# A change to a kernel

A Trainium2 kernel in raw Bass. Each change is traced through the code before it is run; then its result is given, and at the end why.

## The inputs

From the reference program:

~~~python
kernel_name = 'mk_adj_preln_d2_adj_512_130db9'
_drawn_inputs = setup_inputs
def setup_inputs(seed: int = 0):
    np.random.seed(seed)
    _w = jnp.asarray
    def _rec_inputs():
        import jax
        import jax.numpy as jnp
        _gk = jax.random.key(seed)
        x = 7.22e-05 + 1 * jax.random.normal(jax.random.fold_in(_gk, 1), (64, 256, 512), jnp.float32)
        _a = jax.random.bernoulli(jax.random.fold_in(_gk, 2), 0.125, (64, 256, 256))
        _a = jnp.logical_or(_a, jnp.swapaxes(_a, -1, -2))
        _a = jnp.logical_or(_a, jnp.eye(256, dtype=bool))
        _af = _a.astype(jnp.float32)
        _af = _af * jax.random.uniform(jax.random.fold_in(_gk, 3), (64, 256, 256), jnp.float32, 0.05, 1)
        adj = _af
        return x, adj
    x, adj = _rec_inputs()
    def _L0_gnn_setup():
        import jax, jax.numpy as jnp
        import numpy as np
        B, N, D = (8, 2048, 512)
        key = jax.random.key(seed)
        ks = jax.random.split(key, 8)
        scale = 0.5 / np.sqrt(D)
        x = jax.random.normal(ks[0], (B, N, D), dtype=jnp.float32)
        adj = jax.random.uniform(ks[1], (B, N, N), dtype=jnp.float32)
        Wq_w = jax.random.normal(ks[2], (D, D), dtype=jnp.float32) * scale
        Wk_w = jax.random.normal(ks[3], (D, D), dtype=jnp.float32) * scale
        Wv_w = jax.random.normal(ks[4], (D, D), dtype=jnp.float32) * scale
        Wq_b = jnp.zeros((D,), dtype=jnp.float32)
        Wk_b = jnp.zeros((D,), dtype=jnp.float32)
        Wv_b = jnp.zeros((D,), dtype=jnp.float32)
        return {'x': x, 'adj': adj, 'Wq_w': Wq_w, 'Wq_b': Wq_b, 'Wk_w': Wk_w, 'Wk_b': Wk_b, 'Wv_w': Wv_w, 'Wv_b': Wv_b}
    _L0_gnn_all = _L0_gnn_setup()
    _L0_gnn_in = {k: v for k, v in _L0_gnn_all.items() if k in ('Wq_w', 'Wq_b', 'Wk_w', 'Wk_b', 'Wv_w', 'Wv_b', )}
    del _L0_gnn_all
    def _L1_gnn_setup():
        import jax, jax.numpy as jnp
        import numpy as np
        EPS = 1e-06
        key = jax.random.key(seed)
        k1, k2, k3 = jax.random.split(key, 3)
        B, N, F, O = (8, 4096, 512, 512)
        x = jax.random.normal(k1, (B, N, F), dtype=jnp.float32)
        adj = jax.random.uniform(k2, (B, N, N), dtype=jnp.float32)
        W = jax.random.normal(k3, (O, 2 * F), dtype=jnp.float32) * (1.0 / np.sqrt(2 * F))
        return {'x': x, 'adj': adj, 'W': W}
    _L1_gnn_all = _L1_gnn_setup()
    _L1_gnn_in = {k: v for k, v in _L1_gnn_all.items() if k in ('W', )}
    del _L1_gnn_all
    return {
        "x": x,
        "adj": adj,
        "L0_gnn_Wq_w": _L0_gnn_in["Wq_w"],
        "L0_gnn_Wq_b": _L0_gnn_in["Wq_b"],
        "L0_gnn_Wk_w": _L0_gnn_in["Wk_w"],
        "L0_gnn_Wk_b": _L0_gnn_in["Wk_b"],
        "L0_gnn_Wv_w": _L0_gnn_in["Wv_w"],
        "L0_gnn_Wv_b": _L0_gnn_in["Wv_b"],
        "L1_gnn_W": _L1_gnn_in["W"],
    }
def setup_inputs(seed=0):
    import zlib
    import numpy as np
    out = dict(_drawn_inputs(seed))
    spreads = {'L0_gnn_Wq_b': (0.0, 0.1), 'L0_gnn_Wk_b': (0.0, 0.1), 'L0_gnn_Wv_b': (0.0, 0.1)}
    factors = {}
    for name, (base, spread) in spreads.items():
        noise = np.random.default_rng([zlib.crc32(name.encode()), seed]).standard_normal(out[name].shape)
        drawn = base * np.exp(spread * noise) if base else spread * noise
        out[name] = jnp.asarray(drawn.astype(out[name].dtype))
    for name, factor in factors.items():
        out[name] = (out[name] * factor).astype(out[name].dtype)
    return out
~~~

## The kernel

This version passes the check below. Parts that the changes do not touch are left out, as marked.

~~~python
from contextlib import ExitStack
import concourse.bass as bass
from concourse import mybir
F32 = mybir.dt.float32
F32R = mybir.dt.float32r
I32 = mybir.dt.int32
ALU = mybir.AluOpType
ACT = mybir.ActivationFunctionType
AX_X = mybir.AxisListType.X
P = 128
LN_EPS = 1e-5
DEG_EPS = 1e-6
Q = 32
A11, A12, S1, S3, S2, A22, S4 = range(1, 8)
B11, B21, T3, T1, T2, T4, B22 = range(1, 8)
PRODUCTS = (A11, A12, S1, S2, S3, A22, S4)
WEIGHTS = (B11, B21, T1, T2, T3, T4, B22)
ROUNDS = 2
# ... lines 19 to 25 stand in the diff
    return ROUNDS * p + r + 1
def gnn_layers(nc, x, x_t, adj, adj_t, wq, bq, wk, bk, wv_t, bv, w1_t, out):
    graphs, nodes, dim = x.shape
    G = 2
    PAIRS = graphs // G
    NT = nodes // P
    T = G * NT
    DT = dim // P
# ... lines 34 to 41 left out
    t_d = nc.dram_tensor("t_store", (2, P, DT, dim), F32, kind="Internal").ap()
    with ExitStack() as ctx:
        def sb(name, shape, dt=F32):
            return ctx.enter_context(nc.sbuf_tensor(name, shape, dt))
        def sem(name):
            return ctx.enter_context(nc.semaphore(name))
        n_h, n_l = sb("n_h", [P, DT, dim], F32R), sb("n_l", [P, DT, dim], F32R)
        wv_h, wv_l = sb("wv_h", [P, DT, dim], F32R), sb("wv_l", [P, DT, dim], F32R)
        mix_h = {m: sb(f"mix{m}_h", [P, 2, dim], F32R) for m in (B11, B21, T3, T4, B22)}
        mix_l = {m: sb(f"mix{m}_l", [P, 2, dim], F32R) for m in (B11, B21, T3, T4, B22)}
        mix_h[T1], mix_l[T1] = n_h[:, 0:2, :], n_l[:, 0:2, :]
        mix_h[T2], mix_l[T2] = n_h[:, 2:4, :], n_l[:, 2:4, :]
# ... lines 54 to 59 stand in the diff
                  S1: hT_h[:, 0, :], S2: hT_h[:, 1, :], S3: hT_h[:, 2, :], A22: hT_h[:, 3, :]}
        part_l = {A11: g_l[:, 0, :], A12: g_l[:, 1, :], S4: g_l[:, 0, :],
                  S1: hT_l[:, 0, :], S2: hT_l[:, 1, :], S3: hT_l[:, 2, :], A22: hT_l[:, 3, :]}
        kz_h, kz_l = sb("kz_h", [P, 4, 512], F32R), sb("kz_l", [P, 4, 512], F32R)
        v_h, v_l = sb("v_h", [P, T, dim], F32R), sb("v_l", [P, T, dim], F32R)
        w_h, w_l = sb("w_h", [P, G, NT, nodes], F32R), sb("w_l", [P, G, NT, nodes], F32R)
        at_h, at_l = sb("at_h", [P, T, nodes], F32R), sb("at_l", [P, T, nodes], F32R)
        x_in = sb("x_in", [P, T, dim])
        xb = sb("xb", [P, T, dim])
        x1 = sb("x1", [P, T, dim])
# ... lines 70 to 84 stand in the diff
        at_w = tuple(a[:, :, :].rearrange("p t n -> p (t n)").rearrange("p (k o) -> p k o", o=dim) for a in (at_h, at_l))
        ident = sb("ident", [P, P])
        diagonal = sb("diagonal", [P, P], I32)
        ones = sb("ones", [P, 2], F32R)
        minus_half = sb("minus_half", [P, NT])
# ... lines 90 to 102 left out
        sums, sum_inv = sb("sums", [P, T]), sb("sum_inv", [P, T])
        bank = [ctx.enter_context(nc.psum_tensor(f"bank{b}", [P, 512], F32)) for b in range(8)]
# ... lines 105 to 107 left out
        consts, ident_zero, ident_done = sem("consts"), sem("ident_zero"), sem("ident_done")
        diagonal_done = sem("diagonal_done")
# ... lines 110 to 116 stand in the diff
        b22_high, b22_split = sem("b22_high"), sem("b22_split")
        x_loaded, adj_loaded, adjT_loaded = sem("x_loaded"), sem("adj_loaded"), sem("adjT_loaded")
        h_turned, g_turned = sem("h_turned"), sem("g_turned")
        h_stored, g_stored = [sem(f"h_stored{g}") for g in range(G)], [sem(f"g_stored{g}") for g in range(G)]
        h_moved, g_moved = [sem(f"h_moved{g}") for g in range(G)], [sem(f"g_moved{g}") for g in range(G)]
# ... lines 122 to 127 left out
        h_done = [sem(f"h_done{n}") for n in range(2)]
        key_bias_done, xb_done = sem("key_bias_done"), sem("xb_done")
        deg_done = sem("deg_done")
        first_psum, first_high, first_split = sem("first_psum"), sem("first_high"), sem("first_split")
        hT_high, hT_split = sem("hT_high"), sem("hT_split")
        combined, part_high, part_split = sem("combined"), sem("part_high"), sem("part_split")
        at_high, at_split = sem("at_high"), sem("at_split")
        kp_psum, kp_high, kp_split = sem("kp_psum"), sem("kp_high"), sem("kp_split")
        v_psum, v_high, v_split = sem("v_psum"), sem("v_high"), sem("v_split")
        p_psum, z_summed = sem("p_psum"), sem("z_summed")
        p0_copied, u2_copied, u3_copied = sem("p0_copied"), sem("u2_copied"), sem("u3_copied")
        ha1_done, ha0_done = sem("ha1_done"), sem("ha0_done")
# ... lines 140 to 145 stand in the diff
        def steps(engine, first_step, step, last_step, final_step):
            first_step()
# ... lines 148 to 152 left out
        def is_first(i):
            return isinstance(i, int) and i == 1
# ... lines 155 to 169 left out
        def split_w(engine, i, g):
            engine.wait_ge(w_high, G * i + g + 1)
            engine.tensor_tensor(w_l[:, g], w[:, g], w_h[:, g].bitcast(F32), ALU.subtract).then_inc(w_split, 1)
        block = ctx.enter_context(nc.Block())
        @block.sync
        def _(sp):
            def load_x(i):
                sp.dma_start(x_in[:, :, :], x_d[i]).then_inc(x_loaded, 16)
            def load_adjT(i):
                sp.dma_start(adjT[:, :, :], adjT_d[i]).then_inc(adjT_loaded, 16)
# ... lines 180 to 211 stand in the diff
                sp.dma_start(adj_in, adj_d[i]).then_inc(adj_loaded, 16)
            def store_out(j, src):
# ... lines 214 to 225 left out
            sp.dma_start(bv_b[:, :], bv.rearrange("(a d) -> a d", a=1).to_broadcast([P, dim])).then_inc(bv_loaded, 16)
# ... lines 227 to 233 left out
            sp.dma_start(x1[:, :, :], w1_t[0:dim].rearrange("(t p) o -> p t o", p=P)).then_inc(wh_loaded, 16)
            sp.wait_ge(xb_done, T)
            load_x(1)
            def first_step():
                store_blocks(0, 0, h_turned, NT, h_stored)
                store_t(0, T1)
                sp.wait_ge(h_stored[0], 16)
                load_turned(0, 0, h_moved)
                store_blocks(0, 1, h_turned, T, h_stored)
                sp.wait_ge(h_stored[1], 16)
# ... lines 244 to 247 left out
                sp.dma_start(n_d[0], n_h[:, :, :].bitcast(F32)).then_inc(n_stored, 16)
                sp.dma_start(n_d[1], n_l[:, :, :].bitcast(F32)).then_inc(n_stored, 16)
                sp.wait_ge(at_split, 1)
# ... lines 251 to 269 stand in the diff
                load_adjT(i + 1)
# ... lines 271 to 277 stand in the diff
                store_out(i - 1, x_in)
            steps(sp, first_step, step, last_step, final_step)
# ... lines 280 to 282 left out
        def _(pool):
# ... lines 284 to 290 left out
            pool.tensor_scalar(diagonal[:, :], ident[:, :], -1.0, None, ALU.mult).then_inc(diagonal_done, 1)
            def scale_and_shift(n, i, g):
                tiles = slice(NT * g, NT * g + NT)
                pool.wait_ge(moments_done[n], 2 * (G * i + g + 1))
# ... lines 295 to 310 left out
            def low_part(j, m):
                pool.wait_ge(part_high, 7 * j + m)
                pool.tensor_tensor(part_blocks(part_l[m]), part_source(j, m), part_blocks(part_h[m]).bitcast(F32),
                                   ALU.subtract).then_inc(part_split, 1)
# ... lines 315 to 359 left out
            def step(i):
# ... lines 361 to 363 left out
                scale_and_shift(0, i + 1, 0)
# ... lines 365 to 374 stand in the diff
                low_at(i)
# ... lines 376 to 398 left out
        def _(pe):
            def product(dst, terms, start=True, stop=True, more=False):
                for n, (lh, ll, rh, rl) in enumerate(terms):
# ... lines 402 to 404 left out
                    mm = pe.matmul(dst, ll, rh, start=False, stop=last, skip_group_check=more)
                return mm
            def turn_first(dt):
# ... lines 408 to 411 left out
                for t in range(T):
                    mm = pe.transpose(bank[TR_BANK + dt % 2][:, t * P:(t + 1) * P], h[:, t, dt * P:(dt + 1) * P], ident[:, :])
                mm.then_inc(first_psum, 1)
            for o in range(DT):
                pe.wait_ge(wqk_loaded[o], 32)
                for t in range(DT):
                    mm = pe.matmul(bank[t][:, :], xb[:, o, t * P:(t + 1) * P], x1[:, o, :],
# ... lines 419 to 427 left out
            pe.matmul(bank[5][:, :], ones_f, wb_parts[:, 0, :], start=True, stop=True).then_inc(setup_psum, 1)
# ... lines 429 to 432 left out
            pe.matmul(bank[4][:, DT:DT + 1], ones_f, sums[:, 0:1], start=True, stop=True).then_inc(setup_psum, 1)
            pe.wait_ge(n_split, DT)
            def kp(i, dt):
                cols = slice(dt * P, (dt + 1) * P)
                product(bank[KP_BANK[dt]][:, :],
                        [(n_h[:, c, cols], n_l[:, c, cols], hT_h[:, c, :], hT_l[:, c, :]) for c in range(DT)]
                        ).then_inc(kp_psum, 1)
# ... lines 440 to 444 left out
            def all_kp(i):
                pe.wait_ge(hT_split, T * i)
# ... lines 447 to 457 stand in the diff
                for kt in range(NT):
                    keys = slice(g * nodes + kt * P, g * nodes + (kt + 1) * P)
                    dst = bank[SCORE_BANK[g]][:, kt * nodes:(kt + 1) * nodes]
# ... lines 461 to 467 left out
                    else:
                        mm = product(dst, terms)
                mm.then_inc(score_psum, 1)
            def v(i, t):
                if t >= 2:
                    pe.wait_ge(exp_done, NT * (G * i + t - 1))
                rows = slice(t * P, (t + 1) * P)
                product(bank[V_BANK[t]][:, :], [(hT_h[:, c, rows], hT_l[:, c, rows], wv_h[:, c, :], wv_l[:, c, :])
# ... lines 476 to 488 stand in the diff
                if qt == 0:
                    pe.wait_ge(v_split, T * i + NT * (g + 1))
                    pe.wait_ge(w_split, G * i + g + 1)
                cols = slice(qt * P, (qt + 1) * P)
# ... lines 493 to 495 left out
            def strassen(j, p, r):
                part, weight = PRODUCTS[p], WEIGHTS[p]
                dst = {0: X_BANK, 1: Y_BANK, 2: Z_BANK, 3: X_BANK, 4: X_BANK, 5: X_BANK, 6: Z_BANK}[p][r]
                rows = [slice(c * ROUNDS * P + r * P, c * ROUNDS * P + (r + 1) * P) for c in range(2)]
                product(bank[dst][:, :],
                        [(part_h[part][:, rows[c]], part_l[part][:, rows[c]], mix_h[weight][:, c, :], mix_l[weight][:, c, :])
                         for c in range(2)], start=p < 3, more=p in (3, 4, 5, 6)).then_inc(p_psum, 1)
# ... lines 503 to 533 left out
            def step(i):
                j = i - 1
                layer0(i)
                pe.wait_ge(part_split, 7 * j + A11)
# ... lines 538 to 542 left out
                pe.wait_ge(part_split, 7 * j + A12)
# ... lines 544 to 555 stand in the diff
                strassen(j, 3, 1)
                pe.wait_ge(at_split, j + 1)
                pe.wait_ge(z_split, T * j + NT)
                pe.wait_ge(v_split, T * (i + 1))
                az(j, 0, AZ_BANK[0])
                pe.wait_ge(u2_copied, ROUNDS * j + 1)
                strassen(j, 4, 0)
# ... lines 563 to 568 stand in the diff
                pe.wait_ge(u3_copied, ROUNDS * j + 1)
                strassen(j, 5, 0)
                pe.wait_ge(u3_copied, ROUNDS * j + 2)
                strassen(j, 5, 1)
                pe.wait_ge(part_split, 7 * j + S4)
                pe.wait_ge(ha1_done, ROUNDS * j + 1)
                strassen(j, 6, 0)
                pe.wait_ge(ha1_done, ROUNDS * j + 2)
                strassen(j, 6, 1)
# ... lines 578 to 586 stand in the diff
                pe.wait_ge(y_done, T * j + 2)
                av(i, 2, AV_BANK[2])
                pe.wait_ge(y_done, T * j + 3)
                av(i, 3, AV_BANK[3])
            def last_step(i):
# ... lines 592 to 597 left out
                pe.wait_ge(part_split, 7 * j + A11)
                strassen(j, 0, 0)
                strassen(j, 0, 1)
                pe.wait_ge(part_split, 7 * j + A12)
                pe.wait_ge(x1_done, T * i + 1)
                strassen(j, 1, 0)
# ... lines 604 to 615 stand in the diff
                strassen(j, 3, 1)
                pe.wait_ge(at_split, j + 1)
                pe.wait_ge(z_split, T * j + NT)
                pe.wait_ge(x1_done, T * (i + 1))
                az(j, 0, LAST_AZ_BANK[0])
                pe.wait_ge(u2_copied, ROUNDS * j + 1)
                strassen(j, 4, 0)
                pe.wait_ge(u2_copied, ROUNDS * j + 2)
                strassen(j, 4, 1)
                az(j, 1, LAST_AZ_BANK[1])
                pe.wait_ge(part_split, 7 * j + A22)
                pe.wait_ge(u3_copied, ROUNDS * j + 1)
                strassen(j, 5, 0)
                pe.wait_ge(u3_copied, ROUNDS * j + 2)
                strassen(j, 5, 1)
                pe.wait_ge(part_split, 7 * j + S4)
                pe.wait_ge(ha1_done, ROUNDS * j + 1)
                strassen(j, 6, 0)
                pe.wait_ge(ha1_done, ROUNDS * j + 2)
# ... lines 635 to 681 left out
        def _(act):
# ... lines 683 to 694 left out
            def high_mix(m):
                dst = at_w[0] if m in (T1, T2) else mix_h[m][:, :, :]
# ... lines 697 to 707 left out
            def high_kp(i, dt):
                act.wait_ge(kp_psum, DT * i + dt + 1)
                nc.scalar.activation(kz_h[:, dt, :], bank[KP_BANK[dt]][:, :], ACT.Identity,
                                     bias=kp_bias[:, dt:dt + 1]).then_inc(kp_high, 1)
            def exp(i, g):
                act.wait_ge(score_psum, G * i + g + 1)
# ... lines 714 to 716 left out
            def high_v(i, t):
                high(v_h[:, t, :], bank[V_BANK[t]][:, :], v_psum, T * i + t + 1, v_high)
            def high_w(i, g):
                act.wait_ge(w_done, G * i + g + 1)
                nc.scalar.activation(w_h[:, g], w[:, g], ACT.Copy).then_inc(w_high, 1)
# ... lines 722 to 728 stand in the diff
                nc.scalar.activation(ha1[r], bank[X_BANK[r]][:, :], ACT.Copy).then_inc(u3_copied, 1)
            def copy_u2(j, r):
                act.wait_ge(p_psum, PER_PAIR * j + products_done(3, r))
                nc.scalar.activation(u2[r], bank[X_BANK[r]][:, :], ACT.Copy).then_inc(u2_copied, 1)
            def high_z(j, t):
                g, r = divmod(t, NT)
                if g == 0:
                    high(kz_h[:, t, :], z_sum[r], z_summed, ROUNDS * j + r + 1, z_high)
                else:
                    high(kz_h[:, t, :], bank[X_BANK[r]][:, :], p_psum, PER_PAIR * j + products_done(5, r), z_high)
# ... lines 739 to 774 left out
            def layer0(i):
# ... lines 776 to 795 left out
                act.wait_ge(g_moved[0], 64 * (j + 1))
# ... lines 797 to 800 left out
            def step(i):
                j = i - 1
                layer0(i)
                act.wait_ge(g_turned, T * (j + 1))
# ... lines 805 to 809 left out
                act.wait_ge(combined, 4 * j + 1)
                high_part(j, S1)
                act.wait_ge(combined, 4 * j + 2)
# ... lines 813 to 832 stand in the diff
                high_z(j, 2)
                high_z(j, 3)
                act.wait_ge(p_psum, PER_PAIR * j + products_done(5, 1))
# ... lines 836 to 840 left out
            def last_step(i):
# ... lines 842 to 844 left out
                act.wait_ge(z_split, T * j)
                high_v(i, 2)
                high_v(i, 3)
                act.wait_ge(combined, 4 * j + 1)
                high_part(j, S1)
                act.wait_ge(combined, 4 * j + 2)
                high_part(j, S3)
                act.wait_ge(combined, 4 * j + 3)
                high_part(j, S2)
# ... lines 854 to 865 stand in the diff
                copy_u2(j, 1)
                act.wait_ge(w_split, G * (i + 1))
# ... lines 868 to 871 left out
            def final_step(i):
                j = i - 1
                act.wait_ge(p_psum, PER_PAIR * j)
                act.wait_ge(g_moved[0], 64 * (j + 1))
# ... lines 876 to 878 left out
                act.wait_ge(combined, 4 * j + 1)
                high_part(j, S1)
                act.wait_ge(combined, 4 * j + 2)
# ... lines 882 to 887 left out
                act.wait_ge(combined, 4 * j + 3)
                high_part(j, S2)
                high_z(j, 0)
# ... lines 891 to 896 stand in the diff
                act.wait_ge(y_done, T * j)
                copy_u3(j, 0)
                copy_u3(j, 1)
                high_z(j, 2)
# ... lines 901 to 903 left out
        def _(dve):
            def low(dst, src, high_part, high_done, count, done):
# ... lines 906 to 923 stand in the diff
                nc.vector.bn_stats(stats[n][:, t, :], src[:, t, :]).then_inc(stats_done[n], 1)
            def moments(n, i, g):
                tiles = slice(NT * g, NT * g + NT)
                dve.wait_ge(stats_done[n], T * i + NT * (g + 1))
                nc.vector.tensor_tensor(mean_sum[n][:, tiles], stats[n][:, tiles, 1], stats[n][:, tiles, 4],
                                        ALU.add).then_inc(moments_done[n], 1)
# ... lines 930 to 932 left out
                nc.vector.tensor_scalar(var_eps[n][:, tiles], mean_var[n][:, tiles, 1], LN_EPS, None,
                                        ALU.add).then_inc(moments_done[n], 1)
            def layer0_stats(i, g):
                dve.wait_ge(x_loaded, 16 * (i + 1))
                for t in range(NT * g, NT * (g + 1)):
                    tile_stats(0, x_in, t)
                moments(0, i, g)
            def degrees(i):
                dve.wait_ge(adj_loaded, 16 * (i + 1))
                nc.vector.tensor_reduce(deg[:, :], adj_last if is_last(i) else adj_in, AX_X, ALU.add).then_inc(deg_done, 1)
                dve.wait_ge(deg_done, 3 * i + 1)
                nc.vector.tensor_scalar(deg[:, :], deg[:, :], DEG_EPS, None, ALU.max).then_inc(deg_done, 1)
                dve.wait_ge(deg_done, 3 * i + 2)
                nc.vector.reciprocal(deg_inv[:, :], deg[:, :]).then_inc(deg_done, 1)
# ... lines 947 to 991 left out
            def weigh(i, g):
                if g == 0:
                    dve.wait_ge(adjT_loaded, 16 * (i + 1))
                dve.wait_ge(exp_done, T * i + NT * (g + 1))
                nc.vector.tensor_tensor(w[:, g], w[:, g], adjT[:, NT * g:NT * (g + 1), :], ALU.mult).then_inc(w_done, 1)
            def low_v(i, t):
                low(v_l[:, t, :], bank[V_BANK[t]][:, :], v_h[:, t, :], v_high, T * i + t + 1, v_split)
# ... lines 999 to 1006 left out
            def combine_s2(j):
                dve.wait_ge(part_split, 7 * j + S1)
                combine(staged(j), staged(j), quarter(0, 0), ALU.subtract)
# ... lines 1010 to 1026 left out
            def layer1_result(j, t, az_bank, place):
                g, r = divmod(t, NT)
                dve.wait_ge(az_psum, T * j + t + 1)
                if t == 0:
                    dve.wait_ge(part_split, 7 * j + S4)
                else:
                    dve.wait_ge(x2_done, T * j + t)
                dve.wait_ge(*((ha0_done, ROUNDS * j + r + 1) if g == 0 else (ha1_done, ROUNDS * j + r + 1)))
                nc.vector.scalar_tensor_tensor(out=y[:, :], in0=bank[az_bank][:, :],
                                               scalar=deg_inv[:, t:t + 1], in1=(u2, ha1)[g][r],
                                               op0=ALU.mult, op1=ALU.add).then_inc(y_done, 1)
                dve.wait_ge(y_done, T * j + t + 1)
                nc.vector.scalar_tensor_tensor(out=place[:, t, :], in0=y[:, :], scalar=0.0, in1=place[:, t, :],
                                               op0=ALU.max, op1=ALU.add).then_inc(x2_done, 1)
            def layer0_result(i, t, av_bank, dst, free=None):
                dve.wait_ge(xb_done, T * i + t + 1)
# ... lines 1043 to 1045 left out
                nc.vector.scalar_tensor_tensor(out=dst[:, t, :], in0=bank[av_bank][:, :],
                                               scalar=sum_inv[:, t:t + 1], in1=xb[:, t, :],
                                               op0=ALU.mult, op1=ALU.add).then_inc(x1_done, 1)
# ... lines 1049 to 1058 stand in the diff
                layer1_stats(i, 0, dst)
                layer0_result(i, 1, av_banks[1], dst, free)
                layer0_result(i, 2, av_banks[2], dst, free)
                layer1_stats(i, 1, dst)
# ... lines 1063 to 1067 left out
            def first_step():
# ... lines 1069 to 1082 left out
                for g in range(G):
                    split_w(dve, 0, g)
                low_v(0, 1)
                low_v(0, 2)
# ... lines 1087 to 1093 stand in the diff
                key_bias_of(1, 3)
                dve.wait_ge(mixed, 4)
                dve.wait_ge(mix_split, T2)
                finish_layer0(0, AV_BANK, x1, None)
# ... lines 1098 to 1136 stand in the diff
                key_bias_of(i + 1, 1)
                key_bias_of(i + 1, 2)
# ... lines 1139 to 1151 stand in the diff
                j = i - 1
                layer0(i)
                weigh(i, 1)
                low_v(i, 1)
                dve.wait_ge(x2_done, T * j)
                combine_s1(j)
# ... lines 1158 to 1164 stand in the diff
                sum_z(j, 0)
# ... lines 1166 to 1177 stand in the diff
                low_z(j, 3)
                dve.wait_ge(deg_done, 3 * (j + 1))
# ... lines 1180 to 1227 left out
~~~

## The check

Each version is built for the chip and then run in the instruction-level simulator with its race detector on. The run must end, and the outputs must be finite and agree with the reference within bounds. A version can fail by a data race, a semaphore race, a deadlock, NaN or inf, wrong values, a read of memory that it has not written, or a refusal by the build. The simulator fills memory that was never written with NaN and refuses most reads of bytes that still belong to an earlier tile.

## Change 1, to the kernel above

~~~diff
--- before.py
+++ after.py
@@ -19,7 +19,7 @@
 PER_PAIR = len(PRODUCTS) * ROUNDS
 X_BANK, Y_BANK, Z_BANK = (4, 2), (5, 6), (7, 3)
 KP_BANK, V_BANK, SCORE_BANK = (5, 6, 2, 7), (3, 7, 0, 1), (0, 1)
-AZ_BANK, AV_BANK, SUM_BANK = (1, 0, 4, 2), (3, 1, 0, 4), 7
+AZ_BANK, AV_BANK, SUM_BANK = (1, 0, 4, 2), (3, 1, 0, 4), 6
 LAST_AZ_BANK, LAST_AV_BANK, LAST_SUM_BANK = (1, 0, 7, 3), (5, 3, 7, 1), 6
 TR_BANK = 6
 def products_done(p, r):
@@ -54,6 +54,7 @@
         hT_h, hT_l = sb("hT_h", [P, DT, N], F32R), sb("hT_l", [P, DT, N], F32R)
         with nc.sbuf_tensor("g_full", [P, 2, 2, N], F32) as g_full:
             wz_raw = (g_full[:, 0], g_full[:, 1])
+            z_sum = (g_full[:, 0, 0, :], g_full[:, 1, 0, :])
             u2 = (g_full[:, 0, 1, :], g_full[:, 1, 1, :])
         g_h, g_l = sb("g_h", [P, 2, N], F32R), sb("g_l", [P, 2, N], F32R)
         part_h = {A11: g_h[:, 0, :], A12: g_h[:, 1, :], S4: g_h[:, 0, :],
@@ -70,15 +71,13 @@
         h = sb("h", [P, T, dim])
         y = sb("y", [P, dim])
         adjT = sb("adjT", [P, T, nodes])
-        z_full = sb("z_full", [P, ROUNDS, dim])
-        z_sum = (z_full[:, 0], z_full[:, 1])
         w = sb("w", [P, G, NT, nodes])
         ha1 = tuple(w[:, r, :, :].rearrange("p t n -> p (t n)") for r in range(ROUNDS))
         adj_in = w[:, :, :, :].rearrange("p g t n -> p (g t) n")
         wb_parts = w[:, :, :, :].rearrange("p g t n -> p g (t n)")
-        blocks = sb("blocks", [P, Q // 8, DT, NT, Q])
+        blocks = [sb(f"blocks{g}", [P, Q // 8, DT, NT, Q]) for g in range(G)]
         turned = sb("turned", [P, G, P // Q, DT, NT, Q])
-        adj_last = blocks[:, :, :, :, :].rearrange("p j c t b -> p (j c t b)").rearrange("p (t n) -> p t n", n=nodes)
+        adj_last = blocks[0][:, :, :, :, :].rearrange("p j c t b -> p (j c t b)").rearrange("p (t n) -> p t n", n=nodes)
         turned_w = turned[:, :, :, :, :, :].rearrange("p g i c t b -> p (g i c t b)").rearrange("p (t o) -> p t o", o=dim)
         wh_raw = (x1[:, 0:2, :], x1[:, 2:4, :])
         mix_raw = {B11: wz_raw[0], B21: wz_raw[1], B22: wh_raw[1], T3: wb_parts, T1: wh_raw[0], T2: wh_raw[1], T4: wz_raw[1]}
@@ -110,7 +109,7 @@
         parts_done, setup_psum = sem("parts_done"), sem("setup_psum")
         n_high, n_split = sem("n_high"), sem("n_split")
         n_stored, n_loaded = sem("n_stored"), sem("n_loaded")
-        t_stored, t_loaded = sem("t_stored"), sem("t_loaded")
+        t_stored, t_loaded = sem("t_stored"), [sem(f"t{k + 1}_loaded") for k in range(2)]
         u_done, bias_columns_done = sem("u_done"), sem("bias_columns_done")
         wv_high, wv_split = sem("wv_high"), sem("wv_split")
         mixed, mix_high, mix_split = sem("mixed"), sem("mix_high"), sem("mix_split")
@@ -140,6 +139,7 @@
         z_high, z_split = sem("z_high"), sem("z_split")
         score_psum, exp_done = sem("score_psum"), sem("exp_done")
         w_done, w_high, w_split = sem("w_done"), sem("w_high"), sem("w_split")
+        sum_taken = sem("sum_taken")
         sum_psum, sum_inv_done = sem("sum_psum"), sem("sum_inv_done")
         av_psum, x1_done = sem("av_psum"), sem("x1_done")
         az_psum, y_done, x2_done = sem("az_psum"), sem("y_done"), sem("x2_done")
@@ -180,32 +180,34 @@
             def store_blocks(k, g, blocks_done, count, stored):
                 sp.wait_ge(blocks_done, count)
                 sp.dma_start(turned_d[k, g].rearrange("i a j n -> (i a) (j n)"),
-                             blocks[:, :, :, :, :].rearrange("p j c t b -> p (j c t b)")).then_inc(stored[g], 16)
+                             blocks[g][:, :, :, :, :].rearrange("p j c t b -> p (j c t b)")).then_inc(stored[g], 16)
             def load_turned(k, g, moved):
                 for jj in range(P // Q):
                     sp.dma_start(turned[jj * Q:(jj + 1) * Q, g].rearrange("a i c t b -> a i (c t b)"),
                                  turned_d[k, g, :, :, jj].rearrange("i a n -> a i n")).then_inc(moved[g], 16)
-            def move_g(j, with_t=True):
+            def move_g(j, between=None):
+                store_blocks(1, 0, g_turned, T * j + NT, g_stored)
+                if between is not None:
+                    between()
+                store_blocks(1, 1, g_turned, T * (j + 1), g_stored)
                 for g in range(G):
-                    store_blocks(1, g, g_turned, T * j + NT * (g + 1), g_stored)
-                    if with_t:
-                        if g == 0:
-                            sp.wait_ge(kp_psum, DT * (j + 2))
-                        load_t(g)
                     sp.wait_ge(g_stored[g], 16 * (j + 1))
                     load_turned(1, g, g_moved)
+            def parts_made(j, g):
+                sp.wait_ge(*((combined, 4 * (j + 1)) if g == 0 else (part_split, 7 * j + A22)))
             def store_t(k, done):
                 sp.wait_ge(mix_split, done)
                 sp.dma_start(t_d[0, :, 2 * k:2 * k + 2, :], at_w[0].bitcast(F32)).then_inc(t_stored, 16)
                 sp.dma_start(t_d[1, :, 2 * k:2 * k + 2, :], at_w[1].bitcast(F32)).then_inc(t_stored, 16)
             def load_t(k):
                 half = slice(2 * k, 2 * k + 2)
-                sp.dma_start(n_h[:, half, :].bitcast(F32), t_d[0, :, half, :]).then_inc(t_loaded, 16)
-                sp.dma_start(n_l[:, half, :].bitcast(F32), t_d[1, :, half, :]).then_inc(t_loaded, 16)
-            def load_n(j, p):
-                half = slice(2 * (p - 2), 2 * (p - 1))
-                sp.wait_ge(p_psum, PER_PAIR * j + products_done(p, 1))
+                sp.dma_start(n_h[:, half, :].bitcast(F32), t_d[0, :, half, :]).then_inc(t_loaded[k], 16)
+                sp.dma_start(n_l[:, half, :].bitcast(F32), t_d[1, :, half, :]).then_inc(t_loaded[k], 16)
+            def reload_n(j, k, h_blocks):
+                half = slice(2 * k, 2 * k + 2)
+                sp.wait_ge(p_psum, PER_PAIR * j + products_done(2 + k, 1))
                 sp.dma_start(n_h[:, half, :].bitcast(F32), n_d[0, :, half, :]).then_inc(n_loaded, 16)
+                sp.wait_ge(h_stored[k], h_blocks)
                 sp.dma_start(n_l[:, half, :].bitcast(F32), n_d[1, :, half, :]).then_inc(n_loaded, 16)
             def load_adj(i):
                 sp.wait_ge(w_split, G * (i + 1))
@@ -251,19 +253,22 @@
                 load_adjT(1)
             def step(i):
                 j = i - 1
-                sp.wait_ge(xb_done, T * (i + 1))
-                load_x(i + 1)
+                def next_x():
+                    sp.wait_ge(xb_done, T * (i + 1))
+                    load_x(i + 1)
+                move_g(j, next_x)
                 if is_first(i):
                     sp.wait_ge(n_stored, 32)
                     sp.wait_ge(t_stored, 64)
-                move_g(j)
+                sp.wait_ge(kp_psum, DT * (i + 1))
+                load_t(0)
+                load_t(1)
                 store_blocks(0, 0, h_turned, T * i + NT, h_stored)
-                load_n(j, 2)
-                load_n(j, 3)
                 store_blocks(0, 1, h_turned, T * (i + 1), h_stored)
-                load_turned(0, 0, h_moved)
-                sp.wait_ge(h_stored[1], 16 * (i + 1))
-                load_turned(0, 1, h_moved)
+                for g in range(G):
+                    reload_n(j, g, 16 * (i + 1))
+                    parts_made(j, g)
+                    load_turned(0, g, h_moved)
                 store_out(j, x1)
                 load_adj(i)
                 sp.wait_ge(at_split, i + 1)
@@ -271,7 +276,15 @@
             def last_step(i):
                 j = i - 1
                 move_g(j)
-                move_g(i, with_t=False)
+                sp.wait_ge(kp_psum, DT * (i + 1))
+                load_t(0)
+                load_t(1)
+                store_blocks(1, 0, g_turned, T * i + NT, g_stored)
+                store_blocks(1, 1, g_turned, T * (i + 1), g_stored)
+                for g in range(G):
+                    parts_made(j, g)
+                    sp.wait_ge(g_stored[g], 16 * (i + 1))
+                    load_turned(1, g, g_moved)
                 sp.dma_start(adj_last, adj_d[i]).then_inc(adj_loaded, 16)
                 store_out(j, x1)
             def final_step(i):
@@ -365,10 +378,8 @@
                 low_part(j, A11)
                 low_part(j, A12)
                 scale_and_shift(0, i + 1, 1)
-                low_part(j, S1)
-                low_part(j, S3)
                 split_w(pool, i, 1)
-                for m in (S2, A22, S4):
+                for m in (S1, S3, S2, A22, S4):
                     low_part(j, m)
                 for t in range(T):
                     low_hT(i + 1, t)
@@ -447,11 +458,11 @@
                 if not is_first(i):
                     pe.wait_ge(n_loaded, 64 * (i - 1))
                 kp(i, 0)
+                pe.wait_ge(sum_inv_done, i)
                 kp(i, 1)
                 if not is_first(i):
                     pe.wait_ge(y_done, T * (i - 1))
                 kp(i, 2)
-                pe.wait_ge(sum_inv_done, i)
                 kp(i, 3)
             def scores(i, g):
                 queries = slice(g * nodes, (g + 1) * nodes)
@@ -476,13 +487,12 @@
                                                 for c in range(DT)]).then_inc(v_psum, 1)
             def sum_weights(i, dst):
                 pe.wait_ge(w_split, G * (i + 1))
-                for t in range(T):
-                    g, qt = divmod(t, NT)
-                    cols = slice(qt * P, (qt + 1) * P)
+                every = bank[dst][:, :].rearrange("p (g n) -> p g n", g=G)
+                all_ones = ones[:, 0:1].to_broadcast([P, P])
+                for n, part in enumerate((w_h, w_l)):
                     for c in range(NT):
-                        pe.matmul(bank[dst][:, 2 * t:2 * t + 2], w_h[:, g, c, cols], ones[:, :], start=(c == 0), stop=False)
-                        mm = pe.matmul(bank[dst][:, 2 * t:2 * t + 2], w_l[:, g, c, cols], ones[:, :], start=False,
-                                       stop=(c == NT - 1))
+                        mm = pe.matmul(every, all_ones, part[:, :, c, :], start=(n == 0 and c == 0),
+                                       stop=(n == 1 and c == NT - 1))
                 mm.then_inc(sum_psum, 1)
             def av(i, t, dst):
                 g, qt = divmod(t, NT)
@@ -544,12 +554,12 @@
                 strassen(j, 1, 0)
                 strassen(j, 1, 1)
                 pe.wait_ge(part_split, 7 * j + S1)
-                pe.wait_ge(t_loaded, 64 * j + 32)
+                pe.wait_ge(t_loaded[0], 32 * (j + 1))
                 pe.wait_ge(v_split, T * i + 2)
                 strassen(j, 2, 0)
                 strassen(j, 2, 1)
                 pe.wait_ge(part_split, 7 * j + S2)
-                pe.wait_ge(t_loaded, 64 * (j + 1))
+                pe.wait_ge(t_loaded[1], 32 * (j + 1))
                 pe.wait_ge(p0_copied, ROUNDS * j + 1)
                 strassen(j, 3, 0)
                 pe.wait_ge(p0_copied, ROUNDS * j + 2)
@@ -563,6 +573,7 @@
                 pe.wait_ge(u2_copied, ROUNDS * j + 2)
                 strassen(j, 4, 1)
                 az(j, 1, AZ_BANK[1])
+                sum_weights(i, SUM_BANK)
                 pe.wait_ge(part_split, 7 * j + A22)
                 if is_first(i):
                     pe.wait_ge(mix_split, T4)
@@ -578,9 +589,7 @@
                 pe.wait_ge(z_split, T * (j + 1))
                 az(j, 2, AZ_BANK[2])
                 az(j, 3, AZ_BANK[3])
-                pe.wait_ge(ha0_done, ROUNDS * j + 1)
-                sum_weights(i, SUM_BANK)
-                pe.wait_ge(ha0_done, ROUNDS * j + 2)
+                pe.wait_ge(ha0_done, ROUNDS * (j + 1))
                 av(i, 0, AV_BANK[0])
                 pe.wait_ge(y_done, T * j + 1)
                 av(i, 1, AV_BANK[1])
@@ -604,12 +613,12 @@
                 pe.wait_ge(sum_inv_done, i + 1)
                 strassen(j, 1, 1)
                 pe.wait_ge(part_split, 7 * j + S1)
-                pe.wait_ge(t_loaded, 64 * j + 32)
+                pe.wait_ge(t_loaded[0], 32 * (j + 1))
                 pe.wait_ge(x1_done, T * i + 3)
                 strassen(j, 2, 0)
                 strassen(j, 2, 1)
                 pe.wait_ge(part_split, 7 * j + S2)
-                pe.wait_ge(t_loaded, 64 * (j + 1))
+                pe.wait_ge(t_loaded[1], 32 * (j + 1))
                 pe.wait_ge(p0_copied, ROUNDS * j + 1)
                 strassen(j, 3, 0)
                 pe.wait_ge(p0_copied, ROUNDS * j + 2)
@@ -722,7 +731,7 @@
             def high_part(j, m):
                 nc.scalar.activation(part_blocks(part_h[m]), part_source(j, m), ACT.Copy).then_inc(part_high, 1)
             def copy_p0(j, r):
-                act.wait_ge(p_psum, PER_PAIR * j + products_done(0, r))
+                act.wait_ge(p_psum, PER_PAIR * j + products_done(0, ROUNDS - 1))
                 nc.scalar.activation(z_sum[r], bank[X_BANK[r]][:, :], ACT.Copy).then_inc(p0_copied, 1)
             def copy_u3(j, r):
                 act.wait_ge(p_psum, PER_PAIR * j + products_done(4, r))
@@ -813,20 +822,19 @@
                 high_part(j, S3)
                 relu_norm(0, x_in, i + 1, 2)
                 relu_norm(0, x_in, i + 1, 3)
+                act.wait_ge(combined, 4 * j + 3)
+                high_part(j, S2)
                 high_v(i, 3)
                 copy_p0(j, 0)
                 copy_p0(j, 1)
-                act.wait_ge(combined, 4 * j + 3)
-                high_part(j, S2)
                 high_part(j, A22)
                 high_z(j, 0)
                 high_z(j, 1)
                 act.wait_ge(combined, 4 * j + 4)
-                act.wait_ge(p_psum, PER_PAIR * j + products_done(0, 1))
+                act.wait_ge(z_split, T * j + NT)
                 high_part(j, S4)
                 copy_u2(j, 0)
                 copy_u2(j, 1)
-                act.wait_ge(z_split, T * j + NT)
                 act.wait_ge(w_split, G * (i + 1))
                 copy_u3(j, 0)
                 copy_u3(j, 1)
@@ -854,12 +862,13 @@
                 high_part(j, A22)
                 copy_p0(j, 0)
                 copy_p0(j, 1)
-                act.wait_ge(combined, 4 * j + 4)
-                high_part(j, S4)
                 high_z(j, 0)
+                high_z(j, 1)
                 relu_norm(1, x_in, i, 0)
                 relu_norm(1, x_in, i, 1)
-                high_z(j, 1)
+                act.wait_ge(combined, 4 * j + 4)
+                act.wait_ge(z_split, T * j + NT)
+                high_part(j, S4)
                 relu_norm(1, x_in, i, 2)
                 relu_norm(1, x_in, i, 3)
                 copy_u2(j, 0)
@@ -891,6 +900,7 @@
                 high_z(j, 1)
                 high_part(j, A22)
                 act.wait_ge(combined, 4 * j + 4)
+                act.wait_ge(z_split, T * j + NT)
                 high_part(j, S4)
                 copy_u2(j, 0)
                 copy_u2(j, 1)
@@ -906,18 +916,17 @@
                 dve.wait_ge(high_done, count)
                 nc.vector.tensor_tensor(dst, src, high_part.bitcast(F32), ALU.subtract).then_inc(done, 1)
             def turn(t, done):
-                nc.vector.transpose(blocks[:, :, :, t % NT, :].rearrange("p j c b -> p c j b"),
+                nc.vector.transpose(blocks[t // NT][:, :, :, t % NT, :].rearrange("p j c b -> p c j b"),
                                     h[:, t, :].rearrange("p (c j b) -> p c j b", c=DT, b=Q)).then_inc(done, 1)
             def turn_h(i, g):
                 dve.wait_ge(h_done[0], T * i + NT * (g + 1))
-                if g:
-                    dve.wait_ge(h_stored[0], 16 * i)
+                if not is_first(i):
+                    dve.wait_ge(g_stored[g], 16 * (i - 1))
                 for t in range(NT * g, NT * (g + 1)):
                     turn(t, h_turned)
             def turn_g(j, g):
                 dve.wait_ge(h_done[1], T * j + NT * (g + 1))
-                if g:
-                    dve.wait_ge(g_stored[0], 16 * (j + 1))
+                dve.wait_ge(h_stored[g], 16 * (j + 1))
                 for t in range(NT * g, NT * (g + 1)):
                     turn(t, g_turned)
             def tile_stats(n, src, t):
@@ -1049,10 +1058,18 @@
             def layer1_stats(i, t, src):
                 dve.wait_ge(x1_done, T * i + t + 1)
                 tile_stats(1, src, t)
-            def sum_inverses(i, sum_bank):
+            def sum_inverses(i, sum_bank, key_biases):
+                dve.wait_ge(key_bias_done, key_biases)
                 dve.wait_ge(sum_psum, i + 1)
-                every = bank[sum_bank][:, 0:2 * T].rearrange("p (t k) -> p t k", k=2)
-                nc.vector.reciprocal(sum_inv[:, :], every[:, :, 0]).then_inc(sum_inv_done, 1)
+                own = h[:, 0, :].rearrange("p (t n) -> p t n", t=T)
+                every = bank[sum_bank][:, :].rearrange("p (t n) -> p t n", t=T)
+                mask = diagonal[:, :].rearrange("p (a n) -> p a n", a=1).to_broadcast([P, T, P])
+                nc.vector.tensor_tensor(own.bitcast(I32), every.bitcast(I32), mask,
+                                        ALU.bitwise_and).then_inc(sum_taken, 1)
+                dve.wait_ge(sum_taken, 2 * i + 1)
+                nc.vector.tensor_reduce(sums[:, :], own, AX_X, ALU.add).then_inc(sum_taken, 1)
+                dve.wait_ge(sum_taken, 2 * i + 2)
+                nc.vector.reciprocal(sum_inv[:, :], sums[:, :]).then_inc(sum_inv_done, 1)
                 dve.wait_ge(sum_inv_done, i + 1)
             def finish_layer0(i, av_banks, dst, free):
                 layer0_result(i, 0, av_banks[0], dst, free)
@@ -1087,7 +1104,7 @@
                 key_bias_of(1, 0)
                 low_v(0, 3)
                 key_bias_of(1, 1)
-                sum_inverses(0, SUM_BANK)
+                sum_inverses(0, SUM_BANK, T + 1)
                 low_hT(1, 2)
                 low_hT(1, 3)
                 key_bias_of(1, 2)
@@ -1098,39 +1115,35 @@
             def layer0(i):
                 j = i - 1
                 low_kp(i, 0)
-                degrees(j)
+                turn_g(j, 0)
                 low_kp(i, 1)
-                dve.wait_ge(h_stored[1], 16 * i)
-                dve.wait_ge(hT_split, T * i)
-                turn_g(j, 0)
+                turn_g(j, 1)
                 low_kp(i, 2)
                 low_kp(i, 3)
-                turn_g(j, 1)
+                degrees(j)
                 low_v(i, 0)
                 weigh(i, 0)
             def step(i):
                 j = i - 1
                 layer0(i)
                 layer0_stats(i + 1, 0)
-                weigh(i, 1)
-                layer0_stats(i + 1, 1)
-                low_v(i, 1)
                 if not is_first(i):
                     dve.wait_ge(x2_done, T * j)
                 combine_s1(j)
                 combine_s3(j)
+                weigh(i, 1)
+                layer0_stats(i + 1, 1)
+                low_v(i, 1)
                 low_v(i, 2)
-                dve.wait_ge(g_stored[1], 16 * (j + 1))
+                combine_s2(j)
                 turn_h(i + 1, 0)
+                turn_h(i + 1, 1)
                 low_v(i, 3)
-                combine_s2(j)
                 sum_z(j, 0)
                 sum_z(j, 1)
                 low_z(j, 0)
                 low_z(j, 1)
                 combine_s4(j)
-                dve.wait_ge(part_split, 7 * j + A22)
-                turn_h(i + 1, 1)
                 key_bias_of(i + 1, 0)
                 sum_ha1(j, 0)
                 sum_ha1(j, 1)
@@ -1139,13 +1152,13 @@
                 low_z(j, 2)
                 key_bias_of(i + 1, 3)
                 low_z(j, 3)
+                sum_inverses(i, SUM_BANK, T * (i + 1) + 1)
                 dve.wait_ge(deg_done, 3 * (j + 1))
                 sum_ha0(j, 0)
                 layer1_result(j, 0, AZ_BANK[0], x1)
                 sum_ha0(j, 1)
                 layer1_result(j, 1, AZ_BANK[1], x1)
                 layer1_result(j, 2, AZ_BANK[2], x1)
-                sum_inverses(i, SUM_BANK)
                 layer1_result(j, 3, AZ_BANK[3], x1)
                 finish_layer0(i, AV_BANK, x1, 16 * (j + 1))
             def last_step(i):
@@ -1158,7 +1171,7 @@
                 combine_s3(j)
                 low_v(i, 2)
                 low_v(i, 3)
-                sum_inverses(i, LAST_SUM_BANK)
+                sum_inverses(i, LAST_SUM_BANK, T * (i + 1))
                 combine_s2(j)
                 finish_layer0(i, LAST_AV_BANK, x_in, None)
                 combine_s4(j)
@@ -1166,12 +1179,11 @@
                 low_z(j, 0)
                 sum_z(j, 1)
                 low_z(j, 1)
-                dve.wait_ge(h_done[1], T * i + NT)
-                dve.wait_ge(g_stored[1], 16 * (j + 1))
-                turn(0, g_turned)
-                dve.wait_ge(part_split, 7 * j + S4)
-                turn(1, g_turned)
-                turn_g(i, 1)
+                for g in range(G):
+                    dve.wait_ge(h_done[1], T * i + NT * (g + 1))
+                    dve.wait_ge(g_stored[g], 16 * (j + 1))
+                    for t in range(NT * g, NT * (g + 1)):
+                        turn(t, g_turned)
                 sum_ha1(j, 0)
                 sum_ha1(j, 1)
                 low_z(j, 2)
~~~

### Trace

1. The diff, in order.
- `SUM_BANK` goes from 7 to 6.
- `z_sum` moves from `z_full` into `g_full`. `blocks` becomes one tensor per graph, and `adj_last` views `blocks[0]`.
- `t_loaded` becomes two semaphores. `sum_taken` is new.
- SP: `move_g`, `parts_made`, `reload_n`, and the orders in `step` and `last_step`.
- Pool: `split_w` goes ahead of S1 and S3.
- PE: the `sum_inv_done` wait moves to `kp(i, 1)`, `sum_weights` is rewritten and moved, and the `t_loaded` waits change.
- ACT: `copy_p0` waits for both rounds, S4 waits for `z_split`, and calls are reordered.
- DVE: the `turn_*` waits, `sum_inverses` through `h[:, 0]`, and the order of calls.

2. Space. `z_full` was 2*512*4 = 4096 bytes per partition. The second `blocks` tensor holds 4*4*2*32 = 1024 fp32, also 4096 bytes. The net change is zero. `adj_last` needs T*nodes = 1024 elements, which `blocks[0]` has.

3. Does `z_sum` overlap live data? `g_full` leaves its `with` before `g_h` and `g_l` are allocated, so the 8 KiB is apparently shared: `z_sum[0]` falls on `g_h[:, 0]` and `z_sum[1]` on `g_l[:, 0]`, the A11 and S4 parts. A11 is read by product 0 in both rounds. `copy_p0` now waits for `products_done(0, ROUNDS - 1)` = 2, so both reads have ended. S4 is written after `z_split` reaches T*j+2, in `step`, `last_step` and `final_step` alike; that value follows `low_z(j, 0)` and `low_z(j, 1)`, the last readers of `z_sum`. The next A11 follows the products of the pair. `u2` sits on A12's parts as before. The alias is ordered.

4. Does the S4 wait make a cycle? In `step`, ACT issues `high_z(j, 0)` and `high_z(j, 1)` first. DVE runs `sum_z` twice and `low_z` twice before `combine_s4`, and none of these needs S4. In `last_step`, ACT also issues both `high_z` calls before the wait. No cycle.

5. Is bank 6 free for `sum_weights`? In `step` its users are `kp(i, 1)` and `strassen(j, 1, 1)`, since `Y_BANK[1]` = 6. The Strassen combination takes Y into `z_sum`, and `az(j, 0)` waits for `z_split` T*j+2 before the new `sum_weights`. The next `kp(i, 1)` waits for `sum_inv_done` i, which is the sum of pair i-1. Bank 7 was Z: its last reader gives `ha0_done`, and PE waits for ROUNDS*(j+1) before `av`. So `kp(i, 3)` loses nothing by the moved wait.

6. The sum's arithmetic. The stationary operand is a [128, 128] view of one F32R column with step 0; the moving operand `part[:, :, c, :]` is [128, 2, 256], 512 columns and one bank. The start flag stands only on the first of four matmuls, the stop flag on the last. The Trainium skill's PSUM page says that a first matmul clears the bits of its bank and the rest accumulate, so every output row holds the column sums. Column t*128+q, with t = 2g+qt, is query q of tile t. The mask `diagonal` is -1 in int32 on the diagonal and 0 elsewhere, so the AND keeps the raw fp32 bits; the reduction returns one value per row. VectorE has one PSUM input here. The values agree with the old form.

7. Is `h[:, 0]` free as scratch? In `step` pair i+1's tile 0 was turned, then used by `key_bias_of(i + 1, 0)`; the wait is T*(i+1)+1, exactly that use. For i=0 it is T+1 = 5, after `key_bias_of(1, 0)`. In `last_step` no next pair exists. Layer 1 writes `h` only after `x1_done` and moments, which follow `sum_inverses` on DVE. The read-after-write steps are closed by `sum_taken` 2i+1 and 2i+2, and `sums` is reused only after `sum_inv_done`.

8. The `blocks` handshake. `turn_h(i+1, g)` waits for `g_stored[g]` 16*i; pair j = i-1 gives 16*(j+1) = 16*i. `turn_g(j, g)` waits for `h_stored[g]` 16*(j+1), the layer 0 store of pair i. For i=1 these are 16 and 16. `last_step` turns pair i after `g_stored[g]` 16*(j+1). `adj_last` is loaded after SP has waited for `g_stored[0]` 16*(i+1). Each buffer alternates with a full count.

9. The removed `hT_split` wait kept `turned` from being overwritten by layer 1 loads. SP now loads after `g_turned` T*(j+1); DVE turns after `low_kp(i, 0)`, which needs `kp_psum`, and PE starts `all_kp(i)` with `hT_split` T*i. That chain restores the order.

10. `load_turned(0, g)` over pair j's parts. Graph 0 waits for `combined` 4(j+1). `combine_s2` had waited for `part_split` 7j+3, which covers A11 and A12 on Pool. Graph 1 waits for 7j+6, which covers S1, S3, S2 and A22. Where S3 is staged is left out; 7j+6 covers its readers anyway. The same holds in `last_step`.

11. n and T reloads. `load_t` needs `kp_psum` DT*(i+1). Each half owns a semaphore that reaches 32(j+1) only after both DMAs. `reload_n(j, 0)` waits for product 2 (T1), `reload_n(j, 1)` for product 3 (T2). Correct halves.

12. Does the reorder in `step` deadlock? Pool's `split_w` needs `w_high`, then `w_done` from `weigh(i, 1)`, which follows `combine_s1` and `combine_s3`. The printed `combine_s2` wait on S1's low part comes later, so there is no cycle in the printed lines. `combine_s3`'s own waits are left out. `next_x` waits for `xb_done`, which the old code waited for even earlier.

13. Does moving `degrees(j)` expose `w`? It reads `adj_in`, which views `w`, and now comes after `low_kp(i, 3)`. `exp` overwrites `w`. Formerly DVE's `low_kp` increments after `degrees` also ordered the read before scores. `scores` may now proceed without it. The ACT waits at the head of `layer0`, and the lines of `exp` after its `score_psum` wait, are left out, so a `deg_done` or equivalent wait can be neither confirmed nor denied. This is the one access that stays open.

14. Forecast. Aliases, banks, counts and the diagonal sum all close. The riskiest new access with a printed guard is `z_sum` over A11 and S4, closed by `act.wait_ge(z_split, T * j + NT)` and the two-round wait of `copy_p0`. If anything fails, it would be a data race on `w` between `degrees` and `exp`; no printed line establishes it. A pass is the more likely outcome.

Verdict before the run: it passes the check (chance of passing: 62 in 100).

### Result

The version passed the check.

## Why change 1 passed

A near version failed with a semaphore race:

~~~text
SemaphoreRace: PE (I-1114) waits for semaphore $120 t_loaded >= 32, which can be met by SP (I-119) (incremented it to 16), SP (I-120) (incremented it to 32) and also by SP (I-121) (incremented it to 48), SP (I-122) (incremented it to 64): on hardware the wait may pass after either.
~~~

From that version to this one (the hunks that bear on the fault; one other is left out):

~~~diff
--- before.py
+++ after.py
@@ -110,5 +110,5 @@
         n_high, n_split = sem("n_high"), sem("n_split")
         n_stored, n_loaded = sem("n_stored"), sem("n_loaded")
-        t_stored, t_loaded = sem("t_stored"), sem("t_loaded")
+        t_stored, t_loaded = sem("t_stored"), [sem(f"t{k + 1}_loaded") for k in range(2)]
         u_done, bias_columns_done = sem("u_done"), sem("bias_columns_done")
         wv_high, wv_split = sem("wv_high"), sem("wv_split")
@@ -202,10 +202,11 @@
             def load_t(k):
                 half = slice(2 * k, 2 * k + 2)
-                sp.dma_start(n_h[:, half, :].bitcast(F32), t_d[0, :, half, :]).then_inc(t_loaded, 16)
-                sp.dma_start(n_l[:, half, :].bitcast(F32), t_d[1, :, half, :]).then_inc(t_loaded, 16)
-            def load_n(j, p):
-                half = slice(2 * (p - 2), 2 * (p - 1))
-                sp.wait_ge(p_psum, PER_PAIR * j + products_done(p, 1))
+                sp.dma_start(n_h[:, half, :].bitcast(F32), t_d[0, :, half, :]).then_inc(t_loaded[k], 16)
+                sp.dma_start(n_l[:, half, :].bitcast(F32), t_d[1, :, half, :]).then_inc(t_loaded[k], 16)
+            def reload_n(j, k, h_blocks):
+                half = slice(2 * k, 2 * k + 2)
+                sp.wait_ge(p_psum, PER_PAIR * j + products_done(2 + k, 1))
                 sp.dma_start(n_h[:, half, :].bitcast(F32), n_d[0, :, half, :]).then_inc(n_loaded, 16)
+                sp.wait_ge(h_stored[k], h_blocks)
                 sp.dma_start(n_l[:, half, :].bitcast(F32), n_d[1, :, half, :]).then_inc(n_loaded, 16)
             def load_adj(i):
@@ -557,10 +555,10 @@
                 strassen(j, 1, 1)
                 pe.wait_ge(part_split, 7 * j + S1)
-                pe.wait_ge(t_loaded, 64 * j + 32)
+                pe.wait_ge(t_loaded[0], 32 * (j + 1))
                 pe.wait_ge(v_split, T * i + 2)
                 strassen(j, 2, 0)
                 strassen(j, 2, 1)
                 pe.wait_ge(part_split, 7 * j + S2)
-                pe.wait_ge(t_loaded, 64 * (j + 1))
+                pe.wait_ge(t_loaded[1], 32 * (j + 1))
                 pe.wait_ge(p0_copied, ROUNDS * j + 1)
                 strassen(j, 3, 0)
@@ -616,10 +614,10 @@
                 strassen(j, 1, 1)
                 pe.wait_ge(part_split, 7 * j + S1)
-                pe.wait_ge(t_loaded, 64 * j + 32)
+                pe.wait_ge(t_loaded[0], 32 * (j + 1))
                 pe.wait_ge(x1_done, T * i + 3)
                 strassen(j, 2, 0)
                 strassen(j, 2, 1)
                 pe.wait_ge(part_split, 7 * j + S2)
-                pe.wait_ge(t_loaded, 64 * (j + 1))
+                pe.wait_ge(t_loaded[1], 32 * (j + 1))
                 pe.wait_ge(p0_copied, ROUNDS * j + 1)
                 strassen(j, 3, 0)
~~~

It holds because each half of T has its own counter. SP now issues `load_t(0)` and `load_t(1)` back to back, four DMAs of 16, with no wait between them. `then_inc(t_loaded[k], 16)` sends two increments to each semaphore, so `pe.wait_ge(t_loaded[0], 32 * (j + 1))` can be met only when both DMAs of half 0 have landed, and `t_loaded[1]` does the same for half 1.

The near version kept one `t_loaded` for all four. Its message names PE's wait for 32, which SP (I-119) and (I-120) should meet but (I-121) and (I-122) can also meet. Those four are, by the counts 16, 32, 48 and 64, the four loads of the first pair. PE could then start `strassen(j, 2, 0)` on T1 before it had landed. The Trainium skill's DMA page states the rule: DMAs in flight that share one semaphore can fill each other's count, and completion is not first-in, first-out per issuing engine.

In the kernel before the change one counter served, likely because `move_g` issued `load_turned` after `load_t` on the same queue, and PE learned of its completion, through `g_moved` and `part_split`, before its `t_loaded` wait.

On a chip. No chip run of this version is shown, and a pass in the simulator leaves that open.

The trace in hindsight. The forecast was right. Step 11 decided it, "Each half owns a semaphore that reaches 32(j+1) only after both DMAs", though it did not say that the loads are now adjacent and come after `load_turned`. Step 12 is right that `xb_done` is one "which the old code waited for even earlier", since the old `step` began with that wait. Step 8 is right for `last_step`, where SP waits for `g_stored[0]` at 16*(i+1) before it loads `adj_last`. Steps 12 and 13 leaned on left-out lines: the waits in `combine_s3`, and the guard between `degrees` and `exp`. The pass settles for the simulator that step 13's doubt about `w` is no race.

To carry over. When a change brings DMAs that shared a completion semaphore next to each other on a queue, check, for every wait below the combined total that the waiter does not already know to be met, that each increment it does not count is ordered after the wait or after the increments it counts; if not, give it a semaphore of its own, as here, or wait for the combined total.
